# A change to a kernel

A Trainium2 kernel in raw Bass. Each change is traced through the code before it is run; then its result is given, and at the end why.

## The inputs

From the reference program:

~~~python
kernel_name = 'mk_conv_seq_d1_conv_nhwc128_r4_9134ee'
~~~

The reference program's inputs, by name, type and shape:

~~~text
x: float32 [8, 16, 128, 32]
L0_conv_g1: float32 [32]
L0_conv_b1: float32 [32]
L0_conv_qkv_w: float32 [32, 96]
L0_conv_qkv_b: float32 [96]
L0_conv_rpb: float32 [441, 4]
L0_conv_proj_w: float32 [32, 32]
L0_conv_proj_b: float32 [32]
L0_conv_g2: float32 [32]
L0_conv_b2: float32 [32]
L0_conv_fc1_w: float32 [32, 128]
L0_conv_fc1_b: float32 [128]
L0_conv_fc2_w: float32 [128, 32]
L0_conv_fc2_b: float32 [32]
~~~

## The kernel

This version passes the check below. Parts that the changes do not touch are left out, as marked.

~~~python
from contextlib import ExitStack
import concourse.bass as bass
from concourse import mybir
B, H, W, C = 8, 16, 128, 32
HEADS, HD = 4, 8
WH, WW, SHIFT = 4, 32, 2
TOK = WH * WW
GW = W // WW
NG = H // WH
WPI = GW * NG
F = 4 * C
IMG = WPI * C
SCALE = HD ** -0.5
EPS = 1e-5
SLOT_PARTS = ((0, 0, 0, 1, 2, 1), (2, 1, 0, 0, 0, 1))
HIGH, MID, LOW = 0, 1, 2
AUX = 6
NBUF = 3
ROW = GW * 2 * NG * TOK
PAIRS = B * WPI // 2
PPI = WPI // 2
GROUPS = PAIRS // 2
OCTETS = PAIRS // 4
LEAD = 4
AV_LAG = 2
NPROB = 4
_WIDTHS = dict(g1=1, b1=1, qkb=1, qks=1, colscale=128, wqk=128, ident=128, id3=32,
# ... lines 28 to 32 left out
NPCOL = _at
PSPLIT = PCOL["g2"][0]
def swin_kernel(nc, x, params, rel_i_in, rel_j_in, aux_in, scratch, rel_scratch, out):
    fp32, bf16 = mybir.dt.float32, mybir.dt.bfloat16
    ALU, ACT, AX = mybir.AluOpType, mybir.ActivationFunctionType, mybir.AxisListType
    with ExitStack() as ctx:
        def sb(name, shape, dt=fp32):
            return ctx.enter_context(nc.sbuf_tensor(name, shape, dt))
        def sem(name):
            return ctx.enter_context(nc.semaphore(name))
        def two(name):
            return [sem(name + "0"), sem(name + "1")]
        X = sb("X", [128, B * IMG])
        par = sb("par", [128, NPCOL])
        def P(name):
            lo, hi = PCOL[name]
            return par[:, lo:hi]
# ... lines 50 to 61 left out
        pb = sb("pb_full", [128, C])
        f_bias = sb("f_bias", [128, 1])
        neghalf = sb("neghalf", [128, WPI])
        zero = sb("zero", [128, 1])
        q_rows = sb("q_rows", [128, NBUF, ROW], bf16)
        k_rows = sb("k_rows", [128, NBUF, ROW], bf16)
        parts = sb("parts", [128, 2, 3, 2, 512], bf16)
        rest = sb("rest", [128, 2, 512])
# ... lines 70 to 77 left out
        sq = sb("sq", [128, 2, IMG])
        yn = sb("yn", [128, 2, IMG])
        yT = sb("yT", [128, 2, 512])
        yT2 = sb("yT2", [128, B, 512])
        va = sb("va", [128, 2, 16 + WPI * HEADS * 32])
        negm = sb("negm", [128, 2, 16])
        m_hi = sb("m_hi", [16, 2, TOK], bf16)
        m_mid = sb("m_mid", [16, 2, TOK], bf16)
        prob = sb("prob", [128, NPROB, 1024])
        oT = sb("oT", [128, 512])
        rec = sb("rec", [128, 32])
        onorm = sb("onorm", [128, 256])
        onT = sb("onT", [128, 256])
        m_tok = sb("m_tok", [128, 512])
        res = sb("res", [128, 2, IMG])
        hT = [t[:, 2, :].bitcast(fp32) for t in (q_rows, k_rows)]
        def psum(name, cols):
            return ctx.enter_context(nc.psum_tensor(name, [128, cols], fp32))
        ps1, ps2, pq = psum("ps1", 1024), psum("ps2", 1024), psum("pq", 1024)
        pav, pch = psum("pav", 512), psum("pch", 512)
        Q0, Q1 = pq[:, 0:512], pq[:, 512:1024]
        FC1 = (ps1, pq, ps2)
        def first_home(j):
            return ps2 if j in (1, 3) else ps1
        def mlp_home(m, lo):
            return (pav, pch)[m % 2] if m < B - 1 else (Q1 if lo else Q0)
        d_x = [sem(f"d_x{b}") for b in range(B)]
        d_par, d_reli, d_relj = two("d_par"), sem("d_reli"), sem("d_relj")
        d_relraw, d_relscr = sem("d_relraw"), sem("d_relscr")
        d_aux = [sem(f"d_aux{i}") for i in range(NBUF)]
        d_scr = [sem("d_scr_hi"), sem("d_scr_mid"), sem("d_scr_lo")]
        d_first, d_aux_first = sem("d_first"), sem("d_aux_first")
        sel_zero, sel_ready, sel_done = sem("sel_zero"), sem("sel_ready"), sem("sel_done")
        q_first, k_first, lo_first = sem("q_first"), sem("k_first"), sem("lo_first")
        d_qk = [sem(f"d_qk{i}") for i in range(NBUF)]
        d_m = two("d_m")
        d_out = two("d_out")
        zero_q = [sem(f"zero_q{i}") for i in range(NBUF)]
        zero_k = [sem(f"zero_k{i}") for i in range(NBUF)]
        zero_ready, va_ready, half_ready = sem("zero_ready"), sem("va_ready"), sem("half_ready")
        w_ready, b_ps, b_ready, pb_ps, pb_ready = (sem("w_ready"), sem("b_ps"), sem("b_ready"), sem("pb_ps"),
# ... lines 119 to 129 left out
        s2_done, exp_done, av_done = sem("s2_done"), sem("exp_done"), sem("av_done")
        oT_done, otok_done, rec_done, on_done = sem("oT_done"), sem("otok_done"), sem("rec_done"), sem("on_done")
        onTp_done, onT_done, proj_done, x2_done = (sem("onTp_done"), sem("onT_done"), sem("proj_done"),
                                                   sem("x2_done"))
        fc1_done, gelu_done, fc2_done = sem("fc1_done"), sem("gelu_done"), sem("fc2_done")
        mtok_done, res_done = sem("mtok_done"), sem("res_done")
        rel_raw, rel_rest = prob[:, 2, 0:512], prob[:, 3, 0:512]
        block = ctx.enter_context(nc.Block())
        def after(eng, s, count):
            if count > 0:
                eng.wait_ge(s, count)
        def first_norm(n):
            return (1, 0) if n == 1 else (0, max(n - 1, 0))
        def second_norm(m):
            return 1, m + 1
        def img(b):
            return X[:, b * IMG:(b + 1) * IMG]
        def per_window(t):
            return t.rearrange("p (n c) -> p n c", c=C)
        def slot(n, i):
            return i if n == 0 else 1 - i
        def low_parts(n, i):
            return 2 * n + i if n else 1
        def gather_first(eng, part, qk):
            eng.wait_ge(d_scr[part], 16)
            eng.wait_ge((zero_q, zero_k)[qk][0], 1)
            for s in range(6):
                if SLOT_PARTS[qk][s] == part:
                    dst = (q_rows, k_rows)[qk][s:128:8, 0, :].rearrange("p (a n) -> p a n", n=512)
                    src = scratch[0, part].rearrange("u a k e n -> k e (u a) n")[qk]
                    eng.dma_start(dst[:, 4:8], src[:, 4:8]).then_inc(d_first, 16)
        def window_rows(P_, hh, wi):
            at = ((P_ % PPI // 2 * 2 + hh) * NG + 2 * (P_ % 2) + wi) * TOK
            return slice(at, at + TOK)
        def gathered(n):
            return 16 * (13 * (n // NBUF) + (12 if n % NBUF else 0))
        FIRST = -LEAD
        @block.sync
        def _(sp):
# ... lines 169 to 177 left out
            def aux_rows(i):
                lo = 0 if i else ROW // 2
                sp.wait_ge(zero_q[i], 1)
                sp.dma_start(q_rows[AUX:128:8, i, lo:].bitcast(fp32), aux_in[0, :, lo // 2:]).then_inc(d_aux[i], 16)
                sp.wait_ge(zero_k[i], 1)
                sp.dma_start(k_rows[AUX:128:8, i, lo:].bitcast(fp32), aux_in[1, :, lo // 2:]).then_inc(d_aux[i], 16)
            for i in range(2):
                aux_rows(i)
# ... lines 186 to 189 left out
            def scatter(n, part):
                if n > 2:
                    sp.wait_ge(d_qk[(n - 2) % NBUF], gathered(n - 2))
                if n == 2:
                    sp.wait_ge(d_first, 192)
                sp.wait_ge((hi_done, mid_done, lo_done)[part], low_parts(n, 1) if part == LOW else 2 * n + 2)
                sp.dma_start(scratch[n % 2, part].rearrange("u a k e n -> (a k e) u n"),
                             parts[:, n % 2, part, :, :]).then_inc(d_scr[part], 16)
            def gather(n, part, qk):
                sp.wait_ge(d_scr[part], 16 * (n + 1))
                if n >= NBUF:
                    sp.wait_ge(s2_done, PPI * (n - NBUF + 1))
                else:
                    sp.wait_ge((zero_q, zero_k)[qk][n], 1)
                for s in range(6):
                    if SLOT_PARTS[qk][s] == part:
                        dst = (q_rows, k_rows)[qk][s:128:8, n % NBUF, :].rearrange("p (a n) -> p a n", n=512)
                        src = scratch[n % 2, part].rearrange("u a k e n -> k e (u a) n")[qk]
                        sp.dma_start(dst, src).then_inc(d_qk[n % NBUF], 16)
            def clear_max(n):
                sp.wait_ge(s2_done, PPI * (n - NBUF + 1))
                dst = q_rows[AUX:128:32, n % NBUF, :].bitcast(fp32)
                sp.dma_start(dst, aux_in[0, 0:1, :].to_broadcast([4, ROW // 2])).then_inc(d_qk[n % NBUF], 16)
            def send_max(k):
                b, wx = k // GW, k % GW
                for at, t, done in ((AUX, m_hi, mhi_done), (AUX + 32, m_mid, mmid_done)):
                    sp.wait_ge(done, k + 1)
                    sp.dma_start(q_rows[at:128:64, b % NBUF, wx * 1024:(wx + 1) * 1024],
                                 t[:, k % 2, :]).then_inc(d_m[k % 2], 16)
            def scatter_first(part):
                sp.wait_ge((hi_done, mid_done, lo_done)[part], low_parts(0, 1) if part == LOW else 2)
                sp.dma_start(scratch[0, part, 1].rearrange("a k e n -> (a k e) n"),
                             parts[:, 0, part, 1, :]).then_inc(d_scr[part], 16)
# ... lines 223 to 272 left out
            for half in range(2):
                sp.wait_ge(res_done, B + half)
                sp.dma_start(out[:, (B - 1) * IMG + 256 * half:(B - 1) * IMG + 256 * (half + 1)],
                             res[:, 1, 256 * half:256 * (half + 1)]).then_inc(d_out[1], 16)
            sp.wait_ge(d_out[0], 16 * (B // 2))
            sp.wait_ge(d_out[1], 16 * (B // 2 + 1))
        @block.gpsimd
        def _(pool):
            pool.memset(sel[:].rearrange("p k s n -> p (k s n)").bitcast(fp32), 0.0).then_inc(sel_zero, 1)
            pool.memset(q_rows[:, 0, ROW // 2:].bitcast(fp32), 0.0).then_inc(zero_q[0], 1)
            pool.memset(neghalf[:], -0.5).then_inc(half_ready, 1)
            def values_home(i):
                pool.memset(va[:, i], 0.0).then_inc(va_ready, 1)
                pool.wait_ge(va_ready, 2 * i + 1)
                pool.memset(va[:, i, 16:].rearrange("p (n c) -> p n c", c=32)[:, :, HD:HD + 1],
                            1.0).then_inc(va_ready, 1)
# ... lines 289 to 300 left out
            def mean_of(t):
                i, seq = t
                pool.wait_ge(sum_done[i], seq + 1)
                after(pool, xc_done[i], seq)
                pool.tensor_scalar(mean[:, i, :], ssum[:, i, :], 1.0 / C, None, ALU.mult).then_inc(mean_done[i], 1)
            def variance_of(t):
                i, seq = t
                pool.wait_ge(vsum_done[i], seq + 1)
                after(pool, rstd_done[i], seq)
                pool.tensor_scalar(var[:, i, :], vsum[:, i, :], 1.0 / C, EPS, ALU.mult, ALU.add).then_inc(var_done[i], 1)
            def center(t, n):
                i, seq = t
                pool.wait_ge(mean_done[i], seq + 1)
                after(pool, yn_done[i], seq)
                pool.tensor_tensor(per_window(xc[:, i, :]), per_window(img(n)),
                                   mean[:, i, :].unsqueeze(2).to_broadcast([128, WPI, C]),
                                   ALU.subtract).then_inc(xc_done[i], 1)
            def power(t):
                i, seq = t
                pool.wait_ge(var_done[i], seq + 1)
                after(pool, yn_done[i], seq)
                pool.tensor_tensor(rstd[:, i, :], var[:, i, :], neghalf[:], ALU.pow).then_inc(rstd_done[i], 1)
            def scale(t):
                i, seq = t
                pool.wait_ge(rstd_done[i], seq + 1)
                pool.wait_ge(xc_done[i], seq + 1)
                if i == 1 and seq:
                    after(pool, yT2_done, seq - 1)
                else:
                    after(pool, yTp_done[i], seq)
                pool.tensor_tensor(per_window(yn[:, i, :]), per_window(xc[:, i, :]),
                                   rstd[:, i, :].unsqueeze(2).to_broadcast([128, WPI, C]),
                                   ALU.mult).then_inc(yn_done[i], 1)
            def low_part(n, i):
                pool.wait_ge(mid_done, 2 * n + i + 1)
                after(pool, d_scr[LOW], 16 * (n - 1))
                u = slot(n, i)
                pool.tensor_tensor(parts[:, n % 2, LOW, u, :], rest[:, u, :], parts[:, n % 2, MID, u, :],
                                   ALU.subtract).then_inc(lo_done, 1)
            def square(t):
                i, seq = t
                pool.wait_ge(xc_done[i], seq + 1)
                pool.wait_ge(vsum_done[i], seq)
                pool.tensor_tensor(sq[:, i, :], xc[:, i, :], xc[:, i, :], ALU.mult).then_inc(sq_done[i], 1)
            def add_proj_bias(b):
                pool.wait_ge(pb_ready, 1)
                pool.wait_ge(xc_done[first_norm(b)[0]], first_norm(b)[1] + 1)
                pool.tensor_tensor(per_window(img(b)), per_window(img(b)),
                                   pb[:].unsqueeze(1).to_broadcast([128, WPI, C]), ALU.add).then_inc(xpb_done, 1)
            def add_mlp_bias(m):
                pool.wait_ge(xc_done[1], m + 2)
                pool.tensor_tensor(per_window(img(m)), per_window(img(m)),
                                   P("fc2b").unsqueeze(1).to_broadcast([128, WPI, C]), ALU.add).then_inc(xmb_done, 1)
# ... lines 354 to 359 left out
            scale(first_norm(2))
            pool.memset(q_rows[:, 2, :].bitcast(fp32), 0.0).then_inc(zero_q[2], 1)
            for i in range(2):
                low_part(1, i)
            pool.memset(k_rows[:, 2, :].bitcast(fp32), 0.0).then_inc(zero_k[2], 1)
            values_home(1)
            for p in range(0, PAIRS + 1):
# ... lines 367 to 399 left out
        def _(dve):
            dve.memset(zero[:], 0.0).then_inc(zero_ready, 1)
            dve.memset(k_rows[:, 0, ROW // 2:].bitcast(fp32), 0.0).then_inc(zero_k[0], 1)
            def sums(t, n):
                i, seq = t
                after(dve, xc_done[i], seq)
                dve.tensor_reduce(ssum[:, i, :], per_window(img(n)), AX.X, ALU.add).then_inc(sum_done[i], 1)
            def means(t, n):
                i, seq = t
                sums(t, n)
                dve.wait_ge(sum_done[i], seq + 1)
                dve.tensor_scalar(mean[:, i, :], ssum[:, i, :], 1.0 / C, None, ALU.mult).then_inc(mean_done[i], 1)
            def square_sums(t):
                i, seq = t
                dve.wait_ge(sq_done[i], seq + 1)
                after(dve, rstd_done[i], seq)
                dve.tensor_reduce(vsum[:, i, :], per_window(sq[:, i, :]), AX.X, ALU.add).then_inc(vsum_done[i], 1)
            def variances(t):
                i, seq = t
                square_sums(t)
                dve.wait_ge(vsum_done[i], seq + 1)
                dve.tensor_scalar(var[:, i, :], vsum[:, i, :], 1.0 / C, EPS, ALU.mult, ALU.add).then_inc(var_done[i], 1)
            def center(t, n):
                i, seq = t
                dve.wait_ge(mean_done[i], seq + 1)
                after(dve, yn_done[i], seq)
                dve.tensor_tensor(per_window(xc[:, i, :]), per_window(img(n)),
                                  mean[:, i, :].unsqueeze(2).to_broadcast([128, WPI, C]),
                                  ALU.subtract).then_inc(xc_done[i], 1)
            def scale(t):
                i, seq = t
                if i == 1 and seq:
                    after(dve, yT2_done, seq - 1)
                dve.wait_ge(rstd_done[i], seq + 1)
                dve.tensor_tensor(per_window(yn[:, i, :]), per_window(xc[:, i, :]),
                                  rstd[:, i, :].unsqueeze(2).to_broadcast([128, WPI, C]),
                                  ALU.mult).then_inc(yn_done[i], 1)
            def remainder(n, i, src):
                if n > 1:
                    dve.wait_ge(lo_done, low_parts(n - 1, i))
                elif n == 1:
                    dve.wait_ge((lo_done, lo_first)[i], 1)
                dve.wait_ge(hi_done, 2 * n + i + 1)
                u = slot(n, i)
                dve.scalar_tensor_tensor(rest[:, u, :], src, qk_bias[:], parts[:, n % 2, HIGH, u, :],
                                         ALU.add, ALU.subtract).then_inc(rest_done, 1)
            def row_max(j):
                k = j // 2
                if j % 2 == 0:
                    after(dve, mT_done, k - 1)
                dve.wait_ge(s1_done, j + 1)
                dst = negm[:, k % 2].rearrange("p (a g) -> p a g", g=NG)[:, :, 2 * (j % 2):2 * (j % 2) + 2]
                dve.tensor_reduce(dst, first_home(j)[:].rearrange("p (a u n) -> p a u n", u=2, n=TOK), AX.X, ALU.max,
                                  negate=True).then_inc(max_done, 1)
            def middle_max(k):
                dve.wait_ge(mhi_done, k + 1)
                after(dve, d_m[k % 2], 32 * (k // 2))
                dve.tensor_tensor(m_mid[:, k % 2, :], Q1[0:16, 0:TOK], m_hi[:, k % 2, :],
                                  ALU.subtract).then_inc(mmid_done, 1)
            def normalize(q):
                dve.wait_ge(otok_done, q + 1)
                o = pch[:].rearrange("p (n c) -> p n c", c=16)
                after(dve, on_done, q)
                dve.reciprocal(rec[:].unsqueeze(2), o[:, :, HD:HD + 1]).then_inc(rec_done, 1)
                dve.wait_ge(rec_done, q + 1)
                dve.tensor_tensor(onorm[:].rearrange("p (n d) -> p n d", d=HD), o[:, :, 0:HD],
                                  rec[:].unsqueeze(2).to_broadcast([128, 32, HD]), ALU.mult).then_inc(on_done, 1)
            def add_attention(q):
                dve.wait_ge(proj_done, q + 1)
                dve.wait_ge(xpb_done, q // 2 + 1)
                xs = img(q // 2).rearrange("p (g t c) -> p t g c", g=NG, t=GW)[:, 2 * (q % 2):2 * (q % 2) + 2]
                dve.tensor_tensor(xs, xs, pch[:, 0:256].rearrange("p (t g c) -> p t g c", t=2, g=NG),
                                  ALU.add).then_inc(x2_done, 1)
            def mlp_tokens(m, lo=0, hi=512):
                dve.wait_ge(fc2_done, m + 1 + lo // 256)
                after(dve, res_done, m)
                dve.transpose(m_tok[:, lo:hi], mlp_home(m, lo)[:, lo:hi]).then_inc(mtok_done, 1)
            def add_residual(m, lo=0, hi=512):
                dve.wait_ge(mtok_done, m + 1 + lo // 256)
                dve.wait_ge(xmb_done, m + 1)
                after(dve, d_out[m % 2], 16 * (m // 2))
                dve.tensor_tensor(res[:, m % 2, lo:hi], m_tok[:, lo:hi], img(m)[:, lo:hi], ALU.add).then_inc(res_done, 1)
            def channels_second(m):
                i, seq = second_norm(m)
                dve.wait_ge(yn_done[i], seq + 1)
                dve.transpose(yT2[:, m, :], yn[:, i, :]).then_inc(yT2_done, 1)
            def square(t):
                i, seq = t
                dve.wait_ge(xc_done[i], seq + 1)
                after(dve, vsum_done[i], seq)
                dve.tensor_tensor(sq[:, i, :], xc[:, i, :], xc[:, i, :], ALU.mult).then_inc(sq_done[i], 1)
# ... lines 491 to 496 left out
            dve.tensor_scalar(wqk[:], wqk_c[:], P("g1"), None, ALU.mult).then_inc(w_ready, 1)
            variances(first_norm(0))
            dve.wait_ge(d_x[1], 16)
            means(first_norm(1), 1)
            center(first_norm(1), 1)
            dve.wait_ge(b_ps, 1)
            dve.scalar_tensor_tensor(qk_bias[:], P("qkb"), P("qks"), ps1[:, 0:1], ALU.mult,
                                     ALU.add).then_inc(b_ready, 1)
            variances(first_norm(1))
# ... lines 506 to 516 left out
            dve.wait_ge(b_ready, 1)
            remainder(0, 0, pch[:])
            remainder(0, 1, pav[:])
            dve.wait_ge(mid_done, 1)
            dve.wait_ge(rest_done, 1)
            dve.tensor_tensor(parts[:, 0, LOW, 0, :], rest[:, 0, :], parts[:, 0, MID, 0, :], ALU.subtract) \
                .then_inc(lo_first, 1)
            variances(first_norm(2))
            dve.wait_ge(sel_done, 1)
            dve.tensor_copy(k_rows[:, 0, 0:1024], ps2[:]).then_inc(k_first, 1)
            dve.wait_ge(sel_done, 2)
            dve.tensor_copy(k_rows[:, 0, 1024:1536], pch[:]).then_inc(k_first, 1)
            dve.tensor_copy(k_rows[:, 0, 1536:2048], pav[:]).then_inc(k_first, 1)
            row_max(0)
            dve.wait_ge(b_ps, 2)
            dve.tensor_scalar(v_bias[:], Q0[:, 0:128], P("vb"), None, ALU.add).then_inc(b_ready, 1)
            dve.tensor_tensor(f_bias[:], Q0[:, 128:129], P("fc1b"), ALU.add).then_inc(b_ready, 1)
            row_max(1)
            dve.wait_ge(pb_ps, 1)
            dve.tensor_tensor(pb[:], Q0[:, 256:256 + C], P("pb"), ALU.add).then_inc(pb_ready, 1)
            remainder(1, 0, pav[:])
            middle_max(0)
            row_max(2)
            remainder(1, 1, pch[:])
            row_max(3)
            dve.tensor_scalar(w1[:], P("w1"), P("g2"), None, ALU.mult).then_inc(w_ready, 1)
            def copy_oT(q):
                dve.wait_ge(av_done, 4 * q + 4)
                dve.wait_ge(otok_done, q)
                dve.tensor_copy(oT[:], pav[:]).then_inc(oT_done, 1)
            def copy_onT(q):
                dve.wait_ge(onTp_done, q + 1)
                dve.wait_ge(proj_done, q)
                dve.tensor_copy(onT[:], pch[:, 0:256]).then_inc(onT_done, 1)
            for p in range(PAIRS):
                b, s = p // PPI, p % PPI
                n = b + 2
                if p % 4 == 0 and 0 <= (p - 8) // 4 < OCTETS:
                    add_attention((p - 8) // 4)
                if s == 0 and 3 <= b + 3 < B:
                    dve.wait_ge(d_x[b + 3], 16)
                    sums(first_norm(b + 3), b + 3)
                if p % 4 == 2 and 0 <= (p - 6) // 4 < OCTETS:
                    normalize((p - 6) // 4)
                if p >= 0 and n < B and s in (1, 3):
                    remainder(n, s // 2, (Q1, Q0)[s // 2])
                if s == 6 and 0 <= b - 2 < B - 2:
                    channels_second(b - 2)
                if s == 4 and 0 <= b - 1 < B - 2:
                    dve.wait_ge(x2_done, 2 * b)
                    sums(second_norm(b - 1), b - 1)
                if s == 5 and 3 <= b + 3 < B:
                    square_sums(first_norm(b + 3))
                if s == 7 and 0 <= b - 1 < B - 2:
                    square_sums(second_norm(b - 1))
                if s == 7 and b == B - 1:
                    scale(second_norm(b - 1))
                if p % 2 == 0 and 0 <= (p + 2) // 2 < GROUPS:
                    middle_max((p + 2) // 2)
                if 0 <= p < PAIRS - LEAD:
                    row_max(p + LEAD)
                if s == 4 and b == B - 1:
                    dve.wait_ge(x2_done, 2 * b)
                    means(second_norm(b - 1), b - 1)
                    center(second_norm(b - 1), b - 1)
                    square(second_norm(b - 1))
                    variances(second_norm(b - 1))
            add_attention(OCTETS - 2)
            channels_second(B - 2)
            copy_oT(OCTETS - 1)
            normalize(OCTETS - 1)
            copy_onT(OCTETS - 1)
            mlp_tokens(0)
            add_attention(OCTETS - 1)
            dve.wait_ge(x2_done, OCTETS)
            means(second_norm(B - 1), B - 1)
            center(second_norm(B - 1), B - 1)
            add_residual(0)
            mlp_tokens(1)
            variances(second_norm(B - 1))
            add_residual(1)
            for m in range(2, B - 1):
                mlp_tokens(m)
                add_residual(m)
                if m == B - 5:
                    channels_second(B - 1)
            for half in range(2):
                mlp_tokens(B - 1, 256 * half, 256 * (half + 1))
                add_residual(B - 1, 256 * half, 256 * (half + 1))
        @block.scalar
        def _(act):
            def square(t):
                i, seq = t
                act.wait_ge(xc_done[i], seq + 1)
                after(act, vsum_done[i], seq)
                act.activation(sq[:, i, :], xc[:, i, :], ACT.Square).then_inc(sq_done[i], 1)
            def copy_yT(n, src):
                i, seq = first_norm(n)
                act.wait_ge(yTp_done[i], seq + 1)
                after(act, vp_done, n - 1)
                act.activation(yT[:, n % 2, :], src, ACT.Copy).then_inc(yT_done, 1)
            def high_part(n, i, src):
                act.wait_ge(qk_done, n + 1)
                after(act, d_scr[HIGH], 16 * (n - 1))
                act.activation(parts[:, n % 2, HIGH, slot(n, i), :], src, ACT.Identity,
                               bias=qk_bias[:]).then_inc(hi_done, 1)
            def middle_part(n, i):
                act.wait_ge(rest_done, 2 * n + i + 1)
                after(act, d_scr[MID], 16 * (n - 1))
                act.activation(parts[:, n % 2, MID, slot(n, i), :], rest[:, slot(n, i), :], ACT.Copy).then_inc(mid_done, 1)
            def values(n):
                act.wait_ge(vp_done, n + 1)
                after(act, av_done, PPI * (n - 1))
                act.activation(va[:, n % 2, 16:].rearrange("p (n c) -> p n c", c=32)[:, :, 0:HD],
                               Q0.rearrange("p (n c) -> p n c", c=HD), ACT.Copy).then_inc(va_done, 1)
            def high_max(k):
                act.wait_ge(mT_done, k + 1)
                after(act, d_m[k % 2], 32 * (k // 2))
                act.activation(m_hi[:, k % 2, :], Q1[0:16, 0:TOK], ACT.Copy).then_inc(mhi_done, 1)
            def exponential(j):
                act.wait_ge(s2_done, j + 1)
                after(act, av_done, j - NPROB + 1)
                act.activation(prob[:, j % NPROB, :], ps2[:], ACT.Exp).then_inc(exp_done, 1)
            def gelu(m, half):
                act.wait_ge(fc1_done, 2 * m + half + 1)
                after(act, fc2_done, m - 1)
                act.activation(hT[m % 2][:, 1024 * half:1024 * (half + 1)], FC1[(2 * m + half) % 3][:], ACT.Gelu,
                               bias=f_bias[:]).then_inc(gelu_done, 1)
            act.dma_start(par[:, 0:PSPLIT], params[:, 0:PSPLIT]).then_inc(d_par[0], 16)
            act.wait_ge(zero_ready, 1)
            act.activation(k_rows[:, 1, :].bitcast(fp32), zero[:].to_broadcast([128, ROW // 2]),
                           ACT.Copy).then_inc(zero_k[1], 1)
            act.activation(q_rows[:, 1, :].bitcast(fp32), zero[:].to_broadcast([128, ROW // 2]),
                           ACT.Copy).then_inc(zero_q[1], 1)
            square(first_norm(0))
            act.wait_ge(d_par[0], 16)
            act.activation(ident_b[:], P("ident"), ACT.Copy).then_inc(ident_ready, 1)
            square(first_norm(1))
            act.wait_ge(d_par[1], 16)
            act.activation(id3_b[:], P("id3"), ACT.Copy).then_inc(ident_ready, 1)
            act.wait_ge(d_relraw, 16)
            act.activation(rel_parts[:, HIGH, :], rel_raw, ACT.Copy).then_inc(relj_hi, 1)
            copy_yT(0, Q0)
            act.wait_ge(relj_rest, 1)
            act.activation(rel_parts[:, MID, :], rel_rest, ACT.Copy).then_inc(relj_mid, 1)
# ... lines 662 to 664 left out
            act.wait_ge(b_ready, 1)
            high_part(0, 0, pch[:])
            high_part(0, 1, pav[:])
            middle_part(0, 0)
            copy_yT(1, Q1)
            middle_part(0, 1)
            act.wait_ge(sel_done, 1)
            act.activation(q_rows[:, 0, 0:1024], ps1[:], ACT.Copy).then_inc(q_first, 1)
            act.wait_ge(sel_done, 2)
            act.activation(q_rows[:, 0, 1024:2048], pq[:], ACT.Copy).then_inc(q_first, 1)
            gather_first(act, MID, 0)
            gather_first(act, MID, 1)
            high_part(1, 0, pav[:])
            high_part(1, 1, pch[:])
            for p in range(FIRST, PAIRS):
                b, s = p // PPI, p % PPI
                n = b + 2
                if p >= 0 and n < B:
# ... lines 683 to 686 left out
                    if s == 2:
                        high_part(n, 1, Q0)
                if p % 4 == 3 and 0 <= (p - 7) // 4 < OCTETS:
                    q = (p - 7) // 4
                    act.wait_ge(onTp_done, q + 1)
                    after(act, proj_done, q)
                    act.activation(onT[:], pch[:, 0:256], ACT.Copy).then_inc(onT_done, 1)
                if s == 5 and 1 <= b + 1 < B:
                    if b == 0:
                        act.wait_ge(va_ready, 4)
                    values(b + 1)
                if p % 4 == 1 and 0 <= (p - 5) // 4 < OCTETS:
                    q = (p - 5) // 4
                    act.wait_ge(av_done, 4 * q + 4)
                    after(act, otok_done, q)
                    act.activation(oT[:], pav[:], ACT.Copy).then_inc(oT_done, 1)
                if p % 2 == 0 and 0 <= (p + 2) // 2 < GROUPS:
                    high_max((p + 2) // 2)
                if 0 <= p < PAIRS:
                    exponential(p)
                if p >= 0 and n < B and s in (1, 3):
                    middle_part(n, s // 2)
                if p == -2:
                    middle_part(1, 0)
                    middle_part(1, 1)
                    act.wait_ge(va_ready, 2)
                    values(0)
                if s == 3 and 3 <= b + 3 < B:
                    square(first_norm(b + 3))
                if s == 5 and 0 <= b - 1 < B - 2:
                    square(second_norm(b - 1))
            for m in range(B):
                gelu(m, 0)
                gelu(m, 1)
        @block.tensor
        def _(pe):
            def transpose_first(n, dst):
                i, seq = first_norm(n)
                pe.wait_ge(yn_done[i], seq + 1)
                for g in range(NG):
                    mm = pe.transpose(dst[:, 128 * g:128 * (g + 1)], yn[:, i, 128 * g:128 * (g + 1)], P("ident"))
                mm.then_inc(yTp_done[i], 1)
            def project_qk(n, banks):
                pe.wait_ge(yT_done, n + 1)
                for u in range(2):
                    mm = pe.matmul(banks[u], wqk[64 * u:64 * (u + 1), :], yT[64 * u:64 * (u + 1), n % 2, :],
                                   start=True, stop=True)
                mm.then_inc(qk_done, 1)
            def project_v(n):
                for g in range(NG):
                    mm = pe.matmul(Q0[:, 128 * g:128 * (g + 1)], yT[:, n % 2, 128 * g:128 * (g + 1)], wv[:],
                                   start=True, stop=True)
                mm.then_inc(vp_done, 1)
            def transpose_max(k):
                pe.wait_ge(max_done, 2 * k + 2)
                if k:
                    pe.wait_ge(mmid_done, k)
                if k % 4 == 2 and 2 <= (k + 2) // 4 + 1 < B:
                    pe.wait_ge(rest_done, 2 * ((k + 2) // 4 + 1) + 1)
                else:
                    pe.wait_ge(yT_done, 2)
                pe.transpose(Q1[0:16, 0:TOK], negm[:, k % 2, :], P("ident")).then_inc(mT_done, 1)
            def bias_s1(j):
                home = first_home(j)
                if j < 2:
                    pe.wait_ge(q_first, 1)
# ... lines 753 to 763 left out
            def scores_s1(j):
# ... lines 765 to 774 left out
                for hh in range(2):
                    for wi in range(2):
                        rows = window_rows(j, hh, wi)
                        at = 256 * hh + 128 * wi
                        for e in range(2):
                            mm = pe.matmul(home[:, 512 * e + at:512 * e + at + TOK],
                                           q_rows[64 * e:64 * e + 64, b % NBUF, rows],
                                           k_rows[64 * e:64 * e + 64, b % NBUF, rows],
                                           start=False, stop=hh == 1 and wi == 1)
                mm.then_inc(s1_done, 1)
            def bias_s2(j):
                if j == 0:
                    pe.wait_ge(max_done, LEAD)
                    pe.wait_ge(d_relj, 16)
                    pe.wait_ge(ident_ready, 2)
                after(pe, exp_done, j)
                for e in range(2):
                    for c in range(GW):
                        pe.matmul(ps2[32 * c:32 * (c + 1), 512 * e:512 * (e + 1)], id3_b[0:96, :],
                                  rel_j[0:96, c, e].unsqueeze(2).to_broadcast([96, 2, 2, TOK]),
                                  start=True, stop=False)
            def scores_s2(j):
# ... lines 797 to 799 left out
                for hh in range(2):
                    for wi in range(2):
                        rows = window_rows(j, hh, wi)
                        at = 256 * hh + 128 * wi
                        for e in range(2):
                            mm = pe.matmul(ps2[:, 512 * e + at:512 * e + at + TOK],
                                           k_rows[64 * e:64 * e + 64, b % NBUF, rows],
                                           q_rows[64 * e:64 * e + 64, b % NBUF, rows],
                                           start=False, stop=hh == 1 and wi == 1)
                mm.then_inc(s2_done, 1)
            def weighted_values(j):
                b = j // PPI
                if j % PPI == 0:
                    pe.wait_ge(va_done, b + 1)
                if j % 4 == 0:
                    after(pe, oT_done, j // 4)
                if j == 0:
                    pe.wait_ge(rest_done, 4)
                pe.wait_ge(exp_done, j + 1)
                for wi in range(2):
                    g, wx = 2 * (j % 2) + wi, j % PPI // 2
                    for h in range(HEADS):
                        at = 16 * (1 - wi) + ((g * GW + wx) * HEADS + h) * 32
                        src = (h % 2) * 512 + (h // 2) * 256 + wi * 128
                        mm = pe.matmul(pav[32 * h:32 * (h + 1), 128 * (j % 4):128 * (j % 4 + 1)],
                                       va[:, b % 2, at:at + 32], prob[:, j % NPROB, src:src + 128],
                                       start=wi == 0, stop=wi == 1)
                mm.then_inc(av_done, 1)
            def fc1(m):
                pe.wait_ge(yT2_done, m + 1)
                if m == 0:
                    pe.wait_ge(max_done, PAIRS)
                    pe.wait_ge(mmid_done, GROUPS)
                    pe.wait_ge(va_done, B)
                else:
                    pe.wait_ge(gelu_done, 2 * m - 1)
                if m == 1:
                    pe.wait_ge(exp_done, PAIRS)
                for wx in range(GW):
                    bank = FC1[(2 * m + wx // 2) % 3][:, 512 * (wx % 2):512 * (wx % 2 + 1)]
                    mm = pe.matmul(bank, w1[32 * wx:32 * (wx + 1), :], yT2[32 * wx:32 * (wx + 1), m, :], start=True,
                                   stop=True)
                    if wx % 2 == 1:
                        mm.then_inc(fc1_done, 1)
            def fc2(m):
                pe.wait_ge(gelu_done, 2 * m + 2)
                if m == 0:
                    pe.wait_ge(oT_done, OCTETS)
                elif m == 1:
                    pe.wait_ge(x2_done, OCTETS)
                elif m < B - 1:
                    pe.wait_ge(mtok_done, m - 1)
                parts_of = ((0, 512),) if m < B - 1 else ((0, 256), (256, 512))
                for lo, hi in parts_of:
                    for wx in range(GW):
                        mm = pe.matmul(mlp_home(m, lo)[32 * wx:32 * (wx + 1), lo:hi], P("w2"),
                                       hT[m % 2][:, 512 * wx + lo:512 * wx + hi], start=True, stop=True)
                    mm.then_inc(fc2_done, 1)
            pe.wait_ge(w_ready, 1)
            mm = pe.matmul(ps1[:, 0:1], wqk_c[0:64, :], P("b1")[0:64, :], start=True, stop=True)
            mm.then_inc(b_ps, 1)
            def keep_busy(count, home):
                for _ in range(count):
                    pe.matmul(home, P("ident"), P("ident"), start=True, stop=True)
            def select_rows(blocks, homes):
                for part in (3, HIGH, MID, LOW):
                    if part < 3:
                        pe.wait_ge((hi_done, mid_done, lo_first)[part], 1)
                    for qk in range(2):
                        for i, a in enumerate(blocks):
                            rows = slice(32 * a, 32 * a + 32)
                            src = aux_first[rows, :] if part == 3 else parts[rows, 0, part, 0, :]
                            mm = pe.matmul(homes[qk][i], sel[rows, qk, part, :], src, start=part == 3, stop=part == LOW)
                mm.then_inc(sel_done, 1)
            keep_busy(10, ps2[:, 0:128])
            transpose_first(0, Q0)
            pe.wait_ge(w_ready, 2)
            project_qk(0, (pch[:], pav[:]))
            transpose_first(1, Q1)
            pe.wait_ge(b_ready, 1)
            pe.wait_ge(sel_ready, 8)
            pe.wait_ge(d_aux_first, 16)
            select_rows((0, 1), ((ps1[:, 0:512], ps1[:, 512:1024]), (ps2[:, 0:512], ps2[:, 512:1024])))
            pe.wait_ge(yT_done, 2)
            pe.wait_ge(hi_done, 2)
            pe.wait_ge(rest_done, 2)
            select_rows((2, 3), ((Q0, Q1), (pch[:], pav[:])))
            pe.wait_ge(reli_ready, 1)
            pe.wait_ge(ident_ready, 1)
            def tokens_first(q):
                pe.wait_ge(oT_done, q + 1)
                after(pe, x2_done, q)
                for u in range(4):
                    mm = pe.transpose(pch[:, 128 * u:128 * (u + 1)], oT[:, 128 * u:128 * (u + 1)], P("ident"))
                mm.then_inc(otok_done, 1)
            def channels_first(q):
                pe.wait_ge(on_done, q + 1)
                for t in range(2):
                    mm = pe.transpose(pch[:, 128 * t:128 * (t + 1)], onorm[:, 128 * t:128 * (t + 1)], P("ident"))
                mm.then_inc(onTp_done, 1)
            def project_out(q):
                pe.wait_ge(onT_done, q + 1)
                for t in range(2):
                    mm = pe.matmul(pch[:, 128 * t:128 * (t + 1)], onT[:, 128 * t:128 * (t + 1)], P("wp"),
                                   start=True, stop=True)
                mm.then_inc(proj_done, 1)
            for p in range(FIRST, PAIRS):
                b, s = p // PPI, p % PPI
                n = b + 2
                if p % 4 == 3 and 0 <= (p - 7) // 4 < OCTETS:
                    channels_first((p - 7) // 4)
                if p % 4 == 0 and 0 <= (p - 8) // 4 < OCTETS:
                    project_out((p - 8) // 4)
                if p >= 0 and n < B:
                    if s == 0:
                        pe.wait_ge(va_done, n - 1)
                        transpose_first(n, Q0)
                    if s == 1:
                        pe.wait_ge(mmid_done, (p - 1 + 2) // 2 + 1)
                        project_qk(n, (Q0, Q1))
                if p % 4 == 2 and 0 <= (p - 6) // 4 < OCTETS:
                    tokens_first((p - 6) // 4)
                if s == 5 and 1 <= b + 1 < B:
# ... lines 923 to 928 left out
                if p == -3:
                    pe.wait_ge(w_ready, 4)
                    pe.wait_ge(q_first, 2)
                    pe.matmul(Q0[:, 0:128], P("wv"), b1wide[:], start=True, stop=True)
                    pe.matmul(Q0[:, 128:129], P("w1")[0:32, :], P("b2")[0:32, :], start=True, stop=True) \
                        .then_inc(b_ps, 1)
                    pe.wait_ge(k_first, 3)
                    project_qk(1, (pch[:], pav[:]))
                if p == -2:
                    pe.wait_ge(b_ready, 3)
                    pe.matmul(Q0[:, 256:256 + C], v_bias[:], P("wpb"), start=True, stop=True).then_inc(pb_ps, 1)
                if p == -1:
                    pe.wait_ge(pb_ready, 1)
# ... lines 942 to 947 left out
                    transpose_max((p + 2) // 2)
                if 0 <= p < PAIRS - LEAD:
                    bias_s1(p + LEAD)
                if 0 <= p < PAIRS:
                    scores_s2(p)
                if 0 <= p < PAIRS - LEAD:
                    scores_s1(p + LEAD)
                if p == PAIRS - 2:
                    fc1(0)
            project_out(OCTETS - 2)
            weighted_values(PAIRS - 2)
            weighted_values(PAIRS - 1)
            tokens_first(OCTETS - 1)
            fc1(1)
            channels_first(OCTETS - 1)
            fc2(0)
            project_out(OCTETS - 1)
            fc1(2)
            fc2(1)
            for m in range(3, B):
                fc1(m)
                fc2(m - 1)
            fc2(B - 1)
def _to_tokens(x):
    import numpy as np
    x = np.roll(x, (-SHIFT, -SHIFT), axis=(1, 2))
    x = x.reshape(B, NG, WH, GW, WW, C).transpose(2, 4, 0, 1, 3, 5)
    return np.ascontiguousarray(x.reshape(TOK, B * IMG))
def _from_tokens(y):
    import numpy as np
    y = y.reshape(WH, WW, B, NG, GW, C).transpose(2, 3, 0, 4, 1, 5).reshape(B, H, W, C)
    return np.ascontiguousarray(np.roll(y, (SHIFT, SHIFT), axis=(1, 2)))
def _pack(p):
    import numpy as np
    a = np.zeros((128, NPCOL), np.float32)
    def put(name, v):
        lo, hi = PCOL[name]
        a[:, lo:hi] = v
    def part(name):
        lo, hi = PCOL[name]
        return a[:, lo:hi]
    for n, k in (("g1", "g1"), ("b1", "b1"), ("g2", "g2"), ("b2", "b2")):
        put(n, np.tile(p[k], GW)[:, None])
    put("fc1b", p["fc1_b"][:, None])
    scale = np.tile(np.repeat([SCALE, 1.0], 16), 4).astype(np.float32)
    put("qks", scale[:, None])
    put("colscale", scale[None, :])
    put("vb", np.tile(p["qkv_b"][2 * C:], GW)[:, None])
    put("pb", p["proj_b"][None, :])
    put("fc2b", p["fc2_b"][None, :])
    put("ident", np.eye(128, dtype=np.float32))
    put("w1", np.tile(p["fc1_w"], (GW, 1)))
    put("w2", p["fc2_w"])
    put("id3", np.tile(np.eye(32, dtype=np.float32), (4, 1)))
    wqk, wv, wp, qkb = part("wqk"), part("wv"), part("wp"), part("qkb")
    part("wpb")[0:C] = p["proj_w"]
    for hh in range(2):
# ... lines 1005 to 1011 left out
    for wx in range(GW):
# ... lines 1013 to 1019 left out
def _rel(rpb):
    import numpy as np
    t = rpb.T.reshape(2, 2, 2 * WH - 1, 2 * WW - 1)
    y, xx = np.divmod(np.arange(TOK), WW)
    dy, dx = y[:, None] - y[None, :] + WH - 1, xx[:, None] - xx[None, :] + WW - 1
    full = t[:, :, dy, dx]
    by_i = full.transpose(1, 2, 0, 3).reshape(2, 2, 64, 2, TOK).transpose(0, 2, 1, 3, 4)
    by_j = full.transpose(3, 1, 0, 2)
    return [np.ascontiguousarray(by_i.reshape(TOK, 512)), np.ascontiguousarray(by_j.reshape(TOK, 512))]
# ... lines 1029 to 1034 left out
    for wx in range(GW):
# ... lines 1036 to 1043 left out
    both = np.stack([q, k]).reshape(2, 16, ROW)
# ... lines 1045 to 1047 left out
def kernel(**inputs):
# ... lines 1049 to 1055 left out
    ins = [nc.dram_tensor(k, v.shape, mybir.dt.float32, kind="ExternalInput").ap() for k, v in arrays.items()]
    scratch = nc.dram_tensor("slots", (2, 3, 2, 4, 2, 16, 512), mybir.dt.bfloat16, kind="Internal").ap()
    out = nc.dram_tensor("y_tok", (TOK, B * IMG), mybir.dt.float32, kind="ExternalOutput").ap()
    rel_scratch = nc.dram_tensor("bias_parts", (3, 32, GW, 512), mybir.dt.bfloat16, kind="Internal").ap()
# ... lines 1060 to 1063 left out
~~~

## The check

Each version is built for the chip and then run in the instruction-level simulator with its race detector on. The run must end, and the outputs must be finite and agree with the reference within bounds. A version can fail by a data race, a semaphore race, a deadlock, NaN or inf, wrong values, a read of memory that it has not written, or a refusal by the build. The simulator fills memory that was never written with NaN and refuses most reads of bytes that still belong to an earlier tile.

## Change 1, to the kernel above

~~~diff
--- before.py
+++ after.py
@@ -90,17 +90,21 @@
         onT = sb("onT", [128, 256])
         m_tok = sb("m_tok", [128, 512])
         res = sb("res", [128, 2, IMG])
-        hT = [t[:, 2, :].bitcast(fp32) for t in (q_rows, k_rows)]
+        hT = [t[:, i, :].bitcast(fp32) for i in (2, 0) for t in (q_rows, k_rows)]
         def psum(name, cols):
             return ctx.enter_context(nc.psum_tensor(name, [128, cols], fp32))
-        ps1, ps2, pq = psum("ps1", 1024), psum("ps2", 1024), psum("pq", 1024)
-        pav, pch = psum("pav", 512), psum("pch", 512)
-        Q0, Q1 = pq[:, 0:512], pq[:, 512:1024]
-        FC1 = (ps1, pq, ps2)
+        banks = psum("banks", 4096)
+        ps1, pq, ps2 = (banks[:, 1024 * i:1024 * (i + 1)] for i in range(3))
+        Q0, Q1, pch, pav = banks[:, 1024:1536], banks[:, 1536:2048], banks[:, 3072:3584], banks[:, 3584:4096]
+        FC1_WIDE, FC1_LAST = (banks[:, 0:1536], banks[:, 2048:3584]), Q1
         def first_home(j):
             return ps2 if j in (1, 3) else ps1
+        def chain_home(q):
+            return pch if q < OCTETS - 1 else pav
         def mlp_home(m, lo):
-            return (pav, pch)[m % 2] if m < B - 1 else (Q1 if lo else Q0)
+            if m == B - 3:
+                return ps1[:, 0:512]
+            return pav if m < B - 1 else (Q0 if lo else ps1[:, 512:1024])
         d_x = [sem(f"d_x{b}") for b in range(B)]
         d_par, d_reli, d_relj = two("d_par"), sem("d_reli"), sem("d_relj")
         d_relraw, d_relscr = sem("d_relraw"), sem("d_relscr")
@@ -458,7 +462,7 @@
                                   ALU.subtract).then_inc(mmid_done, 1)
             def normalize(q):
                 dve.wait_ge(otok_done, q + 1)
-                o = pch[:].rearrange("p (n c) -> p n c", c=16)
+                o = chain_home(q).rearrange("p (n c) -> p n c", c=16)
                 after(dve, on_done, q)
                 dve.reciprocal(rec[:].unsqueeze(2), o[:, :, HD:HD + 1]).then_inc(rec_done, 1)
                 dve.wait_ge(rec_done, q + 1)
@@ -468,7 +472,7 @@
                 dve.wait_ge(proj_done, q + 1)
                 dve.wait_ge(xpb_done, q // 2 + 1)
                 xs = img(q // 2).rearrange("p (g t c) -> p t g c", g=NG, t=GW)[:, 2 * (q % 2):2 * (q % 2) + 2]
-                dve.tensor_tensor(xs, xs, pch[:, 0:256].rearrange("p (t g c) -> p t g c", t=2, g=NG),
+                dve.tensor_tensor(xs, xs, chain_home(q)[:, 0:256].rearrange("p (t g c) -> p t g c", t=2, g=NG),
                                   ALU.add).then_inc(x2_done, 1)
             def mlp_tokens(m, lo=0, hi=512):
                 dve.wait_ge(fc2_done, m + 1 + lo // 256)
@@ -547,7 +551,7 @@
             def copy_onT(q):
                 dve.wait_ge(onTp_done, q + 1)
                 dve.wait_ge(proj_done, q)
-                dve.tensor_copy(onT[:], pch[:, 0:256]).then_inc(onT_done, 1)
+                dve.tensor_copy(onT[:], chain_home(q)[:, 0:256]).then_inc(onT_done, 1)
             for p in range(PAIRS):
                 b, s = p // PPI, p % PPI
                 n = b + 2
@@ -586,19 +590,19 @@
             copy_oT(OCTETS - 1)
             normalize(OCTETS - 1)
             copy_onT(OCTETS - 1)
-            mlp_tokens(0)
             add_attention(OCTETS - 1)
             dve.wait_ge(x2_done, OCTETS)
             means(second_norm(B - 1), B - 1)
             center(second_norm(B - 1), B - 1)
+            mlp_tokens(0)
             add_residual(0)
+            variances(second_norm(B - 1))
             mlp_tokens(1)
-            variances(second_norm(B - 1))
             add_residual(1)
             for m in range(2, B - 1):
                 mlp_tokens(m)
                 add_residual(m)
-                if m == B - 5:
+                if m == B - 6:
                     channels_second(B - 1)
             for half in range(2):
                 mlp_tokens(B - 1, 256 * half, 256 * (half + 1))
@@ -637,11 +641,10 @@
                 act.wait_ge(s2_done, j + 1)
                 after(act, av_done, j - NPROB + 1)
                 act.activation(prob[:, j % NPROB, :], ps2[:], ACT.Exp).then_inc(exp_done, 1)
-            def gelu(m, half):
-                act.wait_ge(fc1_done, 2 * m + half + 1)
-                after(act, fc2_done, m - 1)
-                act.activation(hT[m % 2][:, 1024 * half:1024 * (half + 1)], FC1[(2 * m + half) % 3][:], ACT.Gelu,
-                               bias=f_bias[:]).then_inc(gelu_done, 1)
+            def gelu(m, lo, hi, home):
+                act.wait_ge(fc1_done, m + 1)
+                after(act, fc2_done, m - 3)
+                act.activation(hT[m % 4][:, lo:hi], home, ACT.Gelu, bias=f_bias[:]).then_inc(gelu_done, 1)
             act.dma_start(par[:, 0:PSPLIT], params[:, 0:PSPLIT]).then_inc(d_par[0], 16)
             act.wait_ge(zero_ready, 1)
             act.activation(k_rows[:, 1, :].bitcast(fp32), zero[:].to_broadcast([128, ROW // 2]),
@@ -716,8 +719,8 @@
                 if s == 5 and 0 <= b - 1 < B - 2:
                     square(second_norm(b - 1))
             for m in range(B):
-                gelu(m, 0)
-                gelu(m, 1)
+                gelu(m, 1536, 2048, FC1_LAST)
+                gelu(m, 0, 1536, FC1_WIDE[m % 2])
         @block.tensor
         def _(pe):
             def transpose_first(n, dst):
@@ -835,25 +838,27 @@
                     pe.wait_ge(gelu_done, 2 * m - 1)
                 if m == 1:
                     pe.wait_ge(exp_done, PAIRS)
+                    pe.wait_ge(x2_done, OCTETS - 1)
                 for wx in range(GW):
-                    bank = FC1[(2 * m + wx // 2) % 3][:, 512 * (wx % 2):512 * (wx % 2 + 1)]
+                    bank = FC1_WIDE[m % 2][:, 512 * wx:512 * (wx + 1)] if wx < GW - 1 else FC1_LAST
                     mm = pe.matmul(bank, w1[32 * wx:32 * (wx + 1), :], yT2[32 * wx:32 * (wx + 1), m, :], start=True,
                                    stop=True)
-                    if wx % 2 == 1:
-                        mm.then_inc(fc1_done, 1)
+                mm.then_inc(fc1_done, 1)
             def fc2(m):
                 pe.wait_ge(gelu_done, 2 * m + 2)
                 if m == 0:
-                    pe.wait_ge(oT_done, OCTETS)
-                elif m == 1:
                     pe.wait_ge(x2_done, OCTETS)
+                elif m == B - 3:
+                    pe.wait_ge(gelu_done, 2 * B - 2)
+                elif m == B - 2:
+                    pe.wait_ge(mtok_done, B - 3)
                 elif m < B - 1:
-                    pe.wait_ge(mtok_done, m - 1)
+                    pe.wait_ge(mtok_done, m)
                 parts_of = ((0, 512),) if m < B - 1 else ((0, 256), (256, 512))
                 for lo, hi in parts_of:
                     for wx in range(GW):
                         mm = pe.matmul(mlp_home(m, lo)[32 * wx:32 * (wx + 1), lo:hi], P("w2"),
-                                       hT[m % 2][:, 512 * wx + lo:512 * wx + hi], start=True, stop=True)
+                                       hT[m % 4][:, 512 * wx + lo:512 * wx + hi], start=True, stop=True)
                     mm.then_inc(fc2_done, 1)
             pe.wait_ge(w_ready, 1)
             mm = pe.matmul(ps1[:, 0:1], wqk_c[0:64, :], P("b1")[0:64, :], start=True, stop=True)
@@ -890,17 +895,17 @@
                 pe.wait_ge(oT_done, q + 1)
                 after(pe, x2_done, q)
                 for u in range(4):
-                    mm = pe.transpose(pch[:, 128 * u:128 * (u + 1)], oT[:, 128 * u:128 * (u + 1)], P("ident"))
+                    mm = pe.transpose(chain_home(q)[:, 128 * u:128 * (u + 1)], oT[:, 128 * u:128 * (u + 1)], P("ident"))
                 mm.then_inc(otok_done, 1)
             def channels_first(q):
                 pe.wait_ge(on_done, q + 1)
                 for t in range(2):
-                    mm = pe.transpose(pch[:, 128 * t:128 * (t + 1)], onorm[:, 128 * t:128 * (t + 1)], P("ident"))
+                    mm = pe.transpose(chain_home(q)[:, 128 * t:128 * (t + 1)], onorm[:, 128 * t:128 * (t + 1)], P("ident"))
                 mm.then_inc(onTp_done, 1)
             def project_out(q):
                 pe.wait_ge(onT_done, q + 1)
                 for t in range(2):
-                    mm = pe.matmul(pch[:, 128 * t:128 * (t + 1)], onT[:, 128 * t:128 * (t + 1)], P("wp"),
+                    mm = pe.matmul(chain_home(q)[:, 128 * t:128 * (t + 1)], onT[:, 128 * t:128 * (t + 1)], P("wp"),
                                    start=True, stop=True)
                 mm.then_inc(proj_done, 1)
             for p in range(FIRST, PAIRS):
@@ -960,14 +965,14 @@
             tokens_first(OCTETS - 1)
             fc1(1)
             channels_first(OCTETS - 1)
-            fc2(0)
+            fc1(2)
             project_out(OCTETS - 1)
-            fc1(2)
-            fc2(1)
-            for m in range(3, B):
+            fc1(3)
+            for m in range(4, B):
+                fc2(m - 4)
                 fc1(m)
-                fc2(m - 1)
-            fc2(B - 1)
+            for m in range(4, B):
+                fc2(m)
 def _to_tokens(x):
     import numpy as np
     x = np.roll(x, (-SHIFT, -SHIFT), axis=(1, 2))
~~~

### Trace

1. The hunks, in order.
 - `hT` grows from two homes to four, adding slot 0 of `q_rows` and `k_rows`.
 - One PSUM tensor `banks` replaces five. Banks 0-1 are ps1, 2 Q0, 3 Q1, 4-5 ps2, 6 pch, 7 pav. `FC1_WIDE` is banks 0-2 or 4-6, and `FC1_LAST` is bank 3. `chain_home` and `mlp_home` choose new homes.
 - `normalize`, `add_attention` and `copy_onT` read `chain_home`.
 - The DVE tail moves `mlp_tokens(0)` and `variances(7)`, and `channels_second(7)` goes to m == 2.
 - `gelu` covers 512 then 1536 columns, with new waits.
 - `fc1` increments `fc1_done` once per m and gains an `x2_done` wait.
 - `fc2` has new waits and `hT[m % 4]`.
 - The chain's PE writes use `chain_home`, and the PE tail is reordered.

2. Constants: WPI = 16, PAIRS = 64, PPI = 8, GROUPS = 32, OCTETS = 16, ROW = 4096. The PSUM total is 4096 fp32, or 16 KiB, as it was with 3·1024 + 2·512. Every 512-column slice starts on a 2 KiB boundary, so each matmul output stays in one bank. The names are now slices; `pq[:]`, `ps2[:]` and `first_home(j)[:]` slice them again, as the old code did with Q0. The 1536-column gelu reads three banks. The Trainium skill (Advanced Engine Details) allows one instruction to read several PSUM banks, and 1536 is within the ScalarE PSUM limit of 4K.

3. Is hT's slot 0 free when `gelu(2)` writes it? Images map to slot b % 3: image 6 is the last in slot 0 (pairs 48-55), and image 7 is in slot 1. `gelu(2)` waits `fc1_done` 3. `fc1(2)` stands after all scores on PE, and the TensorE page says matmuls complete in program order. The `gather`, `clear_max` and `send_max` of image 6 must precede its scores; the waits inside `scores_s1`/`scores_s2` are partly left out, and the diff does not touch them. Slot size is 4096 bf16 = 2048 fp32, matching `lo:hi` up to 2048. Slot 2 ended at pair 47, before `fc1(0)`. Free.

4. Reuse of hT: `gelu(m)` overwrites what `fc2(m-4)` read and waits `after(act, fc2_done, m - 3)`. For m = 4 the count is 1, so `fc2(0)` is complete; for m = 7 it is 4, so `fc2(3)` is. The distance of four matches the four homes.

5. fc1's banks. `fc1(0)` writes banks 0-3, the set it had before, under `max_done` 64, `mmid_done` 32 and `va_done` 8. Gelu increments run LAST0 = 1, WIDE0 = 2, LAST1 = 3, and so on. `fc1(m)` waits 2m-1, which is LAST(m-1). WIDE(m-2) is count 2m-2, so it is covered too. For m = 2 the value 3 frees banks 0-2 and 3; for m = 7 the value 13 covers WIDE5 (12) and LAST6 (13). `gelu(m)` waits `fc1_done` m+1, one increment per m, on the last matmul.

6. Is bank 6 still used by the attention chain when `fc1(1)` writes it? `fc1(1)` takes banks 4-6 and 3. `exp_done` 64 frees ps2. `x2_done` 15 means `add_attention(14)` has read pch. Chain 15 uses pav, since `chain_home(15)` is pav. No reader of bank 6 remains.

7. Chain 15 in pav. `tokens_first(15)` waits `oT_done` 16, which is `copy_oT(15)`'s increment after its read of pav, itself after `av_done` 64. `channels_first` waits `on_done` 16, after `normalize` read pav. `project_out` waits `onT_done` 16. `add_attention(15)` waits `proj_done` 16. Each write follows the previous read.

8. fc2's homes. m = 0 in pav waits `x2_done` 16, after the last chain read; the removed `oT_done` 16 wait is implied by it. m = 1..4 in pav wait `mtok_done` m, so `mlp_tokens(m-1)` has read it. m = 5 goes to bank 0 and waits `gelu_done` 14, which is WIDE6, the last reader of banks 0-2. m = 6 returns to pav with `mtok_done` 5, after `mlp_tokens(4)`. m = 7 writes bank 1 columns 0:256, then bank 2 columns 256:512. Both were freed by WIDE6, already waited for.

9. Can two engines meet in one bank late on? The PSUM page counts any pair of engines in one bank and quadrant, even at different bytes. While DVE reads bank 0 for m = 5, PE writes bank 7 or 1. While DVE reads bank 1, PE writes bank 2. WIDE7 reads banks 4-6, where PE no longer writes. Moving the second half of m = 7 to Q0 keeps its write away from the first half's read. While WIDE0 reads 0-2, `fc1(1)` writes 3-6. No shared bank.

10. Does the new PE order lock? PE: `tokens_first(15)`, `fc1(1)`, `channels_first(15)`, `fc1(2)`, `project_out(15)`, `fc1(3)`, `fc2(0)`, `fc1(4)`, `fc2(1)`, `fc1(5)`, `fc2(2)`, `fc1(6)`, `fc2(3)`, `fc1(7)`, `fc2(4..7)`. DVE does `add_attention(14)`, `channels_second(6)`, the chain, `means`/`center`, and only then `mlp_tokens(0)`.
 - `fc1(1..3)` need `yT2_done` at most 4 and gelus 0..2, none of which waits on fc2. `gelu(0)` follows `exponential(63)`, whose scores precede on PE.
 - `fc2(0)` needs `x2_done` 16, and `project_out(15)` was issued before it.
 - `fc1(5)` needs `gelu_done` 9, LAST4, which needs `fc2_done` 1. Met.
 - `fc1(6)` needs LAST5, after `fc2(1)`; `fc2(1)` needs `mtok_done` 1, after `fc2(0)`. Met.
 - `fc2(3)` needs `mtok_done` 3, from `mlp_tokens(2)` after `fc2(2)`.
 - `fc1(7)` needs `yT2_done` 8: `channels_second(7)` runs after `add_residual(2)`, which needs no fc2 later than `fc2(2)`.
 - `fc2(5)` needs WIDE6, fed by `fc1(6)` and `fc2_done` 3.
No cycle appears.

11. The DVE move: `variances(7)` now precedes `mlp_tokens(1)`. It needs `sq_done[1]` after `center(7)`, already issued. `channels_second(7)` needs `yn_done[1]` 9, which follows from `var_done` through the `power` and `scale` steps. The Pool tail is left out, but its printed waits (`xc_done[1]` m+2, `yT2_done` 7) are met before these DVE steps. `add_residual(0)` stood before `variances(7)` earlier too, so this pair gains no dependence. `m_tok` stays guarded by `after(dve, res_done, m)`.

12. Values and flags: w1 slice wx writes hidden columns 512·wx onward. `gelu(m, 1536, 2048, FC1_LAST)` takes wx = 3, and the wide call takes wx = 0..2 as 0:1536. fc2 reads `512 * wx + lo` in the same layout after `gelu_done` 2m+2. All fc1 and fc2 matmuls are single start/stop groups, and fc2's four share a bank only across different quadrants. `fc2_done` reaches 8 and 9 for the two last halves, as `mlp_tokens` expects.

13. Nothing found fails. The riskiest access is `fc1(1)` on pch, closed by `pe.wait_ge(x2_done, OCTETS - 1)` with chain 15 moved to pav. Next is `fc2(5)` on bank 0, closed by `pe.wait_ge(gelu_done, 2 * B - 2)`. The remaining doubt is the unprinted Pool tail. The forecast is a pass.

Verdict before the run: it passes the check (chance of passing: 90 in 100).

### Result

The version passed the check. It also gave the right result on a Trainium2 chip.

## Why change 1 passed

A near version failed with a data race:

~~~text
PsumBankConflict: PSUM bank conflict (core 0): DVE READ(banks) and the earlier PE WRITE(banks) both use PSUM bank 7, partitions 0-31, and nothing orders them: the earlier instruction is PE instruction #2631 and engine DVE is only synchronized with PE instructions through #2626.
Prior Instruction I-5220 :  PE Matmult wait:S[mtok_done]>=2 out=[dt.float32@banks_set+3584:[[4096, 32], [1, 512]]] in=[dt.float32@q_rows_set:[[6144, 128], [1, 512]], dt.float32@par_set+904:[[936, 128], [1, 32]]] start_tensor_calc=True stop_tensor_calc=True tile_size=(128, 32) tile_position=(0, 0) 
[cut]
~~~

From that version to this one:

~~~diff
--- before.py
+++ after.py
@@ -103,5 +103,7 @@
             return pch if q < OCTETS - 1 else pav
         def mlp_home(m, lo):
-            return pav if m < B - 1 else (Q0 if lo else ps1[:, 0:512])
+            if m == B - 3:
+                return ps1[:, 0:512]
+            return pav if m < B - 1 else (Q0 if lo else ps1[:, 512:1024])
         d_x = [sem(f"d_x{b}") for b in range(B)]
         d_par, d_reli, d_relj = two("d_par"), sem("d_reli"), sem("d_relj")
@@ -601,5 +603,5 @@
                 mlp_tokens(m)
                 add_residual(m)
-                if m == B - 5:
+                if m == B - 6:
                     channels_second(B - 1)
             for half in range(2):
@@ -847,4 +849,8 @@
                 if m == 0:
                     pe.wait_ge(x2_done, OCTETS)
+                elif m == B - 3:
+                    pe.wait_ge(gelu_done, 2 * B - 2)
+                elif m == B - 2:
+                    pe.wait_ge(mtok_done, B - 3)
                 elif m < B - 1:
                     pe.wait_ge(mtok_done, m)
@@ -966,9 +972,6 @@
                 fc2(m - 4)
                 fc1(m)
-                if m >= 6:
-                    fc2(2 * m - 10 + 0 if m == 6 else 4)
-            fc2(B - 3)
-            fc2(B - 2)
-            fc2(B - 1)
+            for m in range(4, B):
+                fc2(m)
 def _to_tokens(x):
     import numpy as np
~~~

The tail reuses bank 7 (`pav`) for image after image, so it breaks most easily if an fc2 is issued at the wrong place or twice. `pe.wait_ge(mtok_done, m)` lets `fc2(m)` write only after `mlp_tokens(m-1)` has read, and `dve.wait_ge(fc2_done, m + 1 + lo // 256)` counts one increment per fc2 before the last image. Both need each m issued once, in order. The passing loops do that: `fc2(m - 4)` for 0 to 3, then `fc2(m)` for 4 to 7.

In the near version, `fc2(2 * m - 10 + 0 if m == 6 else 4)` gives 2 at m = 6, so `fc2(2)` is issued, then `fc1(6)`, then `fc2(2)` again. The message's write is to offset 3584, bank 7, and waits `S[mtok_done]>=2`, which only `fc2(2)` does. DVE is ordered through #2626, likely the end of the first copy; #2631 is then likely the start of the second, after `fc1(6)`'s four matmuls. The DVE read is not printed; likely it is `mlp_tokens(2)`, whose `fc2_done` 3 the first copy already meets.

The deciding rule is from the message: nothing orders two engines in one bank. The PSUM page says such a collision raises an error on chip. The near version's chip behaviour: not run.

The trace in hindsight. The forecast was right. Steps 8, 10 and 12 decided it: `mtok_done` guards each reuse of `pav`, PE issues each fc2 once, and `fc2_done` ends at 8 and 9. Step 9 is false in one list: "PE writes bank 7 or 1" while DVE reads bank 0. `fc2(7)` waits only `gelu_done` 16, so its second half may write bank 2 then; bank 0 is still not shared. The other counts hold. Steps 3 and 11 leaned on the left-out score waits and Pool tail; the simulator pass settles those for the checker, and the chip run gave the right result. No step stated plainly that one fc2 per image is what keeps `fc2_done` meaningful.

To carry over. When a tail of producers sharing one PSUM bank is reordered, expand the loop's index expressions and check that each producer is issued once and in order, because a repeated one meets its old wait and writes under a reader whose count is already met.
